# A change to a kernel

A Trainium2 kernel in raw Bass. Each change is traced through the code before it is run; then its result is given, and at the end why.

## The inputs

From the reference program:

~~~python
kernel_name = 'mk_decoder_postln_d1_seqx_r8_2a934d'
~~~

The reference program's inputs, by name, type and shape:

~~~text
x: float32 [2, 256, 512]
ctx_4096: float32 [2, 512, 512]
L0_attn_Wq: float32 [512, 512]
L0_attn_bq: float32 [512]
L0_attn_Wk: float32 [512, 512]
L0_attn_bk: float32 [512]
L0_attn_Wv: float32 [512, 512]
L0_attn_bv: float32 [512]
L0_attn_Wo: float32 [512, 512]
L0_attn_bo: float32 [512]
L0_xattn_Wq_w: float32 [512, 512]
L0_xattn_Wq_b: float32 [512]
L0_xattn_Wk_w: float32 [512, 512]
L0_xattn_Wk_b: float32 [512]
L0_xattn_fn_w: float32 [512]
L0_xattn_qn_w: float32 [512]
L0_xattn_kn_w: float32 [512]
L0_ffn_w_gate: float32 [256, 512]
L0_ffn_s_wgate: float32 [256]
L0_ffn_w_up: float32 [256, 512]
L0_ffn_s_wup: float32 [256]
L0_ffn_w_down: float32 [512, 256]
L0_ffn_s_wdown: float32 [512]
L0_ffn_inv_gate: float32 [512]
L0_ffn_inv_up: float32 [512]
L0_ffn_inv_inter: float32 [256]
~~~

## The kernel

This version passes the check below. Parts that the changes do not touch are left out, as marked.

~~~python
import math
from contextlib import ExitStack
import concourse.bass as bass
from concourse import mybir
from concourse.alu_op_type import AluOpType as ALU
ACT = mybir.ActivationFunctionType
F32 = mybir.dt.float32
F32R = mybir.dt.float32r
BF16 = mybir.dt.bfloat16
AX = mybir.AxisListType.X
P = 128
B, L, D = 2, 256, 512
T = B * L
S = 512
H, HD = 32, 16
I = 256
KC = D // P
TT = T // P
ST = S // P
GH = P // HD
NG = B * KC
DUOS = GH // 2
VW = HD + 1
SR = 3 * HD
QMAX = 127.0
LIMIT = 10.0
MAGIC = 1.5 * 2.0 ** 23
MASKED = -3.0e38
ATT_SCALE = HD ** -0.5
def decoder_block(nc, a, out):
    KB, BASE = 1024, 16512
    pe, act, dve, pool = nc.tensor, nc.scalar, nc.vector, nc.gpsimd
    with ExitStack() as ctx:
        def at(name, kb, shape, dt, parts=P):
            return nc.alloc_sbuf_tensor_at(name, [parts] + shape, dt, offset=BASE + int(kb * KB))
        def sem(name):
            return ctx.enter_context(nc.semaphore(name))
        x_hl = at("x_hl", 0, [2, KC, T], F32R)
        attnT_hl = at("attnT_hl", 0, [2, KC, T], F32R)
        wq_hl = at("wq_hl", 16, [2, KC, D], F32R)
        wo_hl = at("wo_hl", 16, [2, KC, D], F32R)
        wk_hl = at("wk_hl", 32, [2, KC, D], F32R)
        xwq_hl = at("xwq_hl", 32, [2, KC, D], F32R)
        wv_hl = at("wv_hl", 48, [2, KC, D], F32R)
# ... lines 45 to 48 left out
        xwk_hl = at("xwk_hl", 112, [2, KC, D], F32R)
        down_hl = at("down_hl", 112, [2, I // P, D], F32R)
        invB = at("invB", 120, [2, D], F32)
# ... lines 52 to 61 left out
        keys = at("keys", 179.5, [2, D], F32)
# ... lines 63 to 76 left out
        cols = at("cols", 205, [12], F32)
        nmax = at("nmax", 205.125, [2, 2 * GH], F32)
        inviB = at("inviB", 205.5, [I], F32)
        raw = {name: at(f"{name}_raw", kb + 8, [KC, D], F32)
               for name, kb in (("x", 0), ("wq", 16), ("wk", 32), ("wv", 48), ("xwk", 112), ("ctx0", 96), ("wo", 16),
                                ("xwq", 32), ("ctx1", 120), ("gu", 96))}
        raw["down"] = at("down_raw", 112 + 4, [I // P, D], F32)
        free_col = [0]
        def col(n=1):
# ... lines 86 to 92 stand in the diff
        logs = [col(4) for _ in range(2)]
        def tail_tile(t, a_kb, b_kb, c_kb):
            return dict(
                x2T=at(f"x2T{t}", a_kb, [2, KC, P], F32R), qT=at(f"qT{t}", a_kb, [2, KC, P], F32R),
                probT=at(f"probT{t}", a_kb, [KC, P], F32), xs=at(f"xs{t}", a_kb, [2, D], F32),
                quT=at(f"quT{t}", a_kb, [2 * KC, P], F32R), qiT=at(f"qiT{t}", a_kb, [I // P, P], F32R),
                qrow=at(f"qrow{t}", b_kb, [D], F32), prob=at(f"prob{t}", b_kb, [D], F32),
                q_gu=at(f"q_gu{t}", b_kb, [2, D], BF16), gate=at(f"gate{t}", b_kb, [I], F32),
                up=at(f"up{t}", b_kb + 1, [I], F32), y=at(f"y{t}", b_kb, [D], F32),
                x3b=at(f"x3b{t}", c_kb, [D], BF16), inter=at(f"inter{t}", c_kb, [I], BF16),
                qi=at(f"qi{t}", c_kb + 0.5, [I], BF16), eg=at(f"eg{t}", c_kb + 1, [I], F32),
                x=x_res[:, t, :], bn=col(6), mv=col(2), rstd=col(), qss=col(), rqs=col(), nm=col(), nb=col(),
                den=col(), rd=col(), am=col(2), sc=col(2), iv=col(2), ai=col(), si=col(), ii=col())
        tl = [tail_tile(0, 183.5, 179.5, 197.5), tail_tile(1, 187.5, 181.5, 195.5),
              tail_tile(2, 153.5, 161.5, 165.5), tail_tile(3, 157.5, 163.5, 167.5)]
        bank = [ctx.enter_context(nc.psum_tensor(f"bank{i}", [P, 512], F32)) for i in range(8)]
        mxa, mxb, sca, scb, pvb = bank[:5]
        HH = GH // 2
        q_dram = nc.dram_tensor("q_dram", [KC, 2, 3, HD, HH, T], F32, kind="Internal").ap()
# ... lines 112 to 119 stand in the diff
        split_hi, split_lo = sem("split_hi"), sem("split_lo")
        xwk_hi, xwk_lo = sem("xwk_hi"), sem("xwk_lo")
        prep_hi, prep_lo = sem("prep_hi"), sem("prep_lo")
        ctx_norm, fn_ready = sem("ctx_norm"), sem("fn_ready")
        qk_hi, qk_lo, v_ready = sem("qk_hi"), sem("qk_lo"), sem("v_ready")
# ... lines 125 to 127 left out
        mx_ready, mx_taken = sem("mx_ready"), sem("mx_taken")
        maxT_hi, maxT_lo = sem("maxT_hi"), sem("maxT_lo")
        sc_ready, sc_taken, pt_masked = sem("sc_ready"), sem("sc_taken"), sem("pt_masked")
        pv_ready, attn_ready = sem("pv_ready"), sem("attn_ready")
        attnT_hi, attnT_lo = sem("attnT_hi"), sem("attnT_lo")
        keys_biased, keys_rms, keys_ready = sem("keys_biased"), sem("keys_rms"), sem("keys_ready")
        keysT_hi, keysT_lo = sem("keysT_hi"), sem("keysT_lo")
# ... lines 135 to 141 stand in the diff
                                 "pT", "av", "quT", "gu", "qiT", "down"])
        taken = {"qk": qk_lo, "v": v_ready, "maxT": maxT_lo, "keys": keys_biased, "keysT": keysT_lo,
# ... lines 144 to 155 stand in the diff
        AHEAD = DUOS + 2
        STEPS = NG * DUOS
        before = {s: [] for s in range(STEPS)}
        among = {s: [] for s in range(STEPS)}
        for n in range(1, B * ST):
            among[2 * n - 1].append(("keys_", n))
            among[2 * n].append(("keys", n))
# ... lines 163 to 188 stand in the diff
            if d == 2 and g + 1 < NG:
                schedule.append(("maxT", g + 1))
            if s:
                schedule.append(("pv", s - 1))
            if s + AHEAD < STEPS:
                schedule.append(("qm", s + AHEAD))
# ... lines 195 to 221 stand in the diff
            return flat.rearrange("p (k t) -> p k t", t=P)
# ... lines 223 to 232 stand in the diff
        prep_tile = {"ctx0": ctx_hl[0], "ctx1": ctx_hl[1], "wo": parts(wo_hl), "xwq": parts(xwq_hl),
                     "gu": parts(gu_hl), "down": parts(down_hl)}
        block = ctx.enter_context(nc.Block())
        @block.sync
        def _(sp):
            def load(name, dst, src):
# ... lines 239 to 249 stand in the diff
                sp.wait_ge(qk_lo, n + 1)
                pair, third = ((0, 2), (1, 0))[n % 2]
                for half in range(2):
                    rows = slice(64 * half, 64 * half + 64)
                    parts = (q_dram, k_dram)[n % 2][n // 2, half].rearrange("s r h t -> (r h) s t")
                    sp.dma_start(parts[:, pair:pair + 2], f32(qk_hl[rows, n % 2])).then_inc(scratch_written[n], 16)
                    sp.dma_start(parts[:, third], f32(qk_hl[rows, n % 2, 0])).then_inc(scratch_written[n], 16)
            def load_stacks(g):
                b, c, slot = g // KC, g % KC, g % 3
                if g >= 3:
                    sp.wait_ge(sc_ready, DUOS * (g - 2))
                for e, (stack, dram) in enumerate(((q_stack, q_dram), (k_stack, k_dram))):
                    if b == 0:
                        sp.wait_ge(scratch_written[2 * c + e], 64)
                    for half in range(2):
                        src = dram[c, half].rearrange("s r h t -> (s r) h t")
                        sp.dma_start(f32(stack[64 * half:64 * half + SR, slot]), src[:, :, b * L:(b + 1) * L])\
                          .then_inc(stack_loaded[slot], 16)
            def load_max(g):
                sp.wait_ge(maxT_lo, g + 1)
                for half in range(2):
                    for part in range(2):
                        p0 = 64 * half + SR + part
                        sp.dma_start(f32(q_stack[p0:p0 + 1, g % 3]).rearrange("o h (q t) -> o (h q) t", q=2),
                                     f32(mT_hl[GH * half:GH * (half + 1), part, :])).then_inc(max_loaded[g % 3], 16)
            sp.wait_ge(consts_ready, 1)
# ... lines 276 to 287 left out
            write_scratch(5)
            load_max(0)
            load_stacks(2)
            write_scratch(6)
            load("ctxr1", fn[:, ST:], a["ctx_rows"][1])
# ... lines 293 to 311 stand in the diff
                    sp.wait_ge(filled["keys"], B * ST)
                    load("x_rows", x_res[:], a["x_rows"])
                    load("down", raw["down"][:], a["w_down"])
                    sp.wait_ge(keys_biased, B * ST)
                    load_row("knw", knwB[:], "kn_w")
                    for dst, name in ((invB[:, 0], "inv_gate"), (invB[:, 1], "inv_up"), (swdB[:], "s_down"),
                                      (swB[:, 0], "s_gate"), (swB[:, 1], "s_up")):
                        load_row("ffn_scales", dst, name)
                    load_row("inv_inter", inviB[:], "inv_inter")
            for t in range(TT):
                sp.wait_ge(t_ready["y"], t + 1)
                sp.dma_start(out[:, t], tl[t]["y"][:]).then_inc(stored[t], 16)
            for t in range(TT):
# ... lines 325 to 338 stand in the diff
                    ins = pe.transpose(bk[:, k * P:(k + 1) * P], src[:, k * P:(k + 1) * P], one)
                ins.then_inc(done, 1)
            def query_max(n):
                g, d = n // DUOS, n % DUOS
                slot = g % 3
# ... lines 344 to 347 left out
                if n:
                    pe.wait_ge(mx_taken, n)
                for e in range(2):
                    p0, i = stack_place(d, e)
                    for qt, dst in ((1, mxa[:, e * L:(e + 1) * L]), (0, mxb[:, e * P:(e + 1) * P])):
# ... lines 353 to 355 left out
                        ins = pe.matmul(dst[:, qt * P:width], ident_b[:], mask_b[:], start=False, stop=True)
                ins.then_inc(mx_ready, 1)
            def key_scores(n):
# ... lines 359 to 364 left out
                for e in range(2):
                    p0, i = stack_place(d, e)
                    for kt, dst in ((0, sca[:, e * L:(e + 1) * L]), (1, scb[:, e * P:(e + 1) * P])):
                        ins = pe.matmul(dst, k_stack[p0:p0 + SR + 2, slot, i, kt * P:(kt + 1) * P],
                                        q_stack[p0:p0 + SR + 2, slot, i, kt * P:L], start=True, stop=True)
                ins.then_inc(sc_ready, 1)
            def mix_values(n):
# ... lines 372 to 379 left out
                for e in range(2):
# ... lines 381 to 385 left out
                    ins = pe.matmul(sums[:, 1, h], w[:, 1], v[1], start=False, stop=True)
                ins.then_inc(pv_ready, 1)
            for kind, n in schedule:
# ... lines 389 to 394 left out
                if (kind, n) not in bank_of:
                    continue
                bk, done = bank_of[kind, n], filled.get(kind)
                if bank_free[kind, n]:
                    pe.wait_ge(*bank_free[kind, n])
                b, q = n // (TT // B), tl[n % TT]
# ... lines 401 to 410 stand in the diff
                elif kind in ("keys_", "keys"):
                    cb, s = n // ST, n % ST
                    if kind == "keys_" and n == 0:
                        pe.wait_ge(xwk_lo, 1)
# ... lines 415 to 421 stand in the diff
                    pe.wait_ge(keys_ready, n + 1)
                    transposes(bk, keys[:, n % 2], ident[:], KC, done)
# ... lines 424 to 435 stand in the diff
                elif kind == "xq":
                    pe.wait_ge(t_ready["x2T_lo"], n + 1)
                    if n == 0:
                        pe.wait_ge(prep_lo, prep_turn["xwq", KC - 1])
                    split_product(bk[:], lambda s, k: q["x2T"][:, s, k, :],
                                  lambda m, k: xwq_hl[:, m, k, :]).then_inc(done, 1)
# ... lines 442 to 444 left out
                elif kind == "sc":
                    pe.wait_ge(t_ready["qT_lo"], n + 1)
                    if n == 0:
                        pe.wait_ge(keysT_lo, B * ST)
                    split_product(bk[:], lambda s, k: q["qT"][:, s, k, :],
                                  lambda m, k: KT_hl[:, m, k, b * S:(b + 1) * S]).then_inc(done, 1)
                elif kind == "pT":
                    pe.wait_ge(t_ready["prob"], n + 1)
                    transposes(bk, q["prob"], ident[:], KC, done)
                elif kind == "av":
                    pe.wait_ge(t_ready["probT"], n + 1)
                    if n == 0:
                        pe.wait_ge(fn_ready, B * ST)
                    for k in range(ST):
                        ins = pe.matmul(bk[:], q["probT"][:, k, :], fn[:, b * ST + k, :], start=(k == 0), stop=(k == ST - 1))
# ... lines 460 to 465 stand in the diff
                    if n == 0:
                        pe.wait_ge(prep_lo, prep_turn["gu", KC - 1])
                    for which in range(2):
                        cs = slice(which * I, (which + 1) * I)
                        for i, (part, k) in enumerate((part, k) for part in range(2) for k in range(KC)):
                            ins = pe.matmul(bk[:, cs], q["quT"][:, which * KC + k, :], gu_hl[:, part, k, cs],
                                            start=(i == 0), stop=(i == 2 * KC - 1))
                    ins.then_inc(done, 1)
                elif kind == "qiT":
                    pe.wait_ge(t_ready["qi"], n + 1)
                    transposes(bk[:].bitcast(BF16), q["qi"][:], ident_b[:], I // P, done)
                elif kind == "down":
                    pe.wait_ge(t_ready["qiT"], n + 1)
                    if n == 0:
                        pe.wait_ge(prep_lo, prep_turn["down", I // P - 1])
                    for i, (part, k) in enumerate((part, k) for part in range(2) for k in range(I // P)):
                        ins = pe.matmul(bk[:], q["qiT"][:, k, :], down_hl[:, part, k, :],
                                        start=(i == 0), stop=(i == 2 * (I // P) - 1))
                    ins.then_inc(done, 1)
        @block.scalar
        def _(_act):
            steps = [0]
            roots = [0]
            def own(ins):
                steps[0] += 1
                ins.then_inc(act_step, 1)
                act.wait_ge(act_step, steps[0])
            def rsqrt(dst, src, scale, eps, bias=0.0):
                roots[0] += 1
                log = logs[roots[0] % 2][:, 0:src.shape[1]]
                own(act.activation(log, src, ACT.Ln, scale=scale, bias=eps))
                return act.activation(dst, log, ACT.Exp, scale=-0.5, bias=bias)
# ... lines 498 to 506 stand in the diff
            for kind, n in schedule:
                if kind in filled:
                    act.wait_ge(filled[kind], n + 1)
                    bk = bank_of[kind, n]
                if kind == "xwk":
                    act.wait_ge(loaded["xwk"], 16)
                    for k in range(KC):
                        ins = act.activation(xwk_hl[:, 0, k, :], raw["xwk"][:, k, :], ACT.Identity,
                                             scale=cols[:, 8 + k:9 + k])
                    ins.then_inc(xwk_hi, 1)
                elif kind == "prep":
                    name, k = n
                    if k == 0:
                        act.wait_ge(loaded[name], 16)
# ... lines 521 to 524 left out
                elif kind == "ctxsq":
# ... lines 526 to 529 left out
                    if s == ST - 1:
                        cs = slice(cb * ST, (cb + 1) * ST)
                        rsqrt(ctx_rms[:, cs], ctx_ss[:, cs], 1.0 / D, eps_rms).then_inc(ctx_norm, 1)
                elif kind == "qk":
                    if n >= 2:
                        act.wait_ge(scratch_written[n - 2], 64)
                    c0 = (n % 2) * KC + n // 2
                    high(qk_hl[:, n % 2, 0, :], bk[:], qk_hi, bias=cols[:, c0:c0 + 1])
                elif kind == "maxT":
                    if n:
                        act.wait_ge(max_loaded[(n - 1) % 3], 64 * ((n - 1) // 3 + 1))
                    high(mT_hl[:, 0, :], bk[0:2 * GH, 0:P], maxT_hi)
                elif kind == "ks":
                    act.wait_ge(sc_ready, n + 1)
                    if n >= 3:
                        act.wait_ge(pv_ready, n - 2)
                    act.activation(PT[:, n % 3, 0:3:2].rearrange("p k e t -> p e k t"),
# ... lines 547 to 553 stand in the diff
                elif kind == "keysT":
                    high(KT_hl[:, 0, :, n * P:(n + 1) * P], by_chunk(bk[:]), keysT_hi)
# ... lines 556 to 562 stand in the diff
                    which = {"o": "2", "av": "3", "down": "4"}[kind]
                    act.wait_ge(t_ready["var" + which], n + 1)
                    rsqrt(q["rstd"], q["mv"][:, 1:2], 1.0, eps_ln).then_inc(t_ready["rstd" + which], 1)
                elif kind == "x2T":
                    high(q["x2T"][:, 0], by_chunk(bk[:]), t_ready["x2T_hi"])
                elif kind == "xq":
                    act.wait_ge(t_ready["qrow"], n + 1)
                    own(act.activation(junk[:], q["qrow"][:], ACT.Square, accum_out=q["qss"]))
                    rsqrt(q["rqs"], q["qss"], 1.0 / D, eps_rms, ln_scale).then_inc(t_ready["rqs"], 1)
                elif kind == "qT":
                    high(q["qT"][:, 0], by_chunk(bk[:]), t_ready["qT_hi"])
                elif kind == "prob":
                    act.wait_ge(t_ready["nb"], n + 1)
                    act.activation(q["prob"][:], bank_of["sc", n][:], ACT.Exp, scale=q["rqs"], bias=q["nb"],
                                   accum_out=q["den"]).then_inc(t_ready["prob"], 1)
                elif kind == "pT":
                    high(q["probT"][:], by_chunk(bk[:]), t_ready["probT"])
                elif kind == "x3":
                    act.wait_ge(t_ready["x3"], n + 1)
                    if n == 0:
                        act.wait_ge(t_ready["x_bo"], TT)
                        act.wait_ge(fn_ready, B * ST)
# ... lines 585 to 587 left out
                elif kind == "gu":
                    act.wait_ge(t_ready["gate"], n + 1)
                    act.activation(q["eg"][:], q["gate"][:], ACT.Exp, scale=-1.0).then_inc(t_ready["eg"], 1)
                elif kind == "qiT":
                    high(q["qiT"][:], by_chunk(bk[:, 0:P].bitcast(BF16)), t_ready["qiT"])
        @block.vector
        def _(_dve):
            steps = [0]
            def own(ins):
                steps[0] += 1
# ... lines 598 to 603 stand in the diff
                dve.wait_ge(ready, count)
                dve.tensor_tensor(dst, src, f32(hi), ALU.subtract).then_inc(done, 1)
            def row_stats(which, n, src):
                own(dve.bn_stats(tl[n]["bn"], src))
                dve.bn_aggr(tl[n]["mv"], tl[n]["bn"]).then_inc(t_ready["var" + which], 1)
# ... lines 609 to 626 stand in the diff
                    dve.wait_ge(xwk_hi, 1)
                    dve.wait_ge(loaded["cols"], 16)
                    for k in range(KC):
                        ins = dve.scalar_tensor_tensor(xwk_hl[:, 1, k, :], raw["xwk"][:, k, :], cols[:, 8 + k:9 + k],
                                                       f32(xwk_hl[:, 0, k, :]), ALU.mult, ALU.subtract)
                    ins.then_inc(xwk_lo, 1)
                elif kind == "fn":
                    if n == 0:
                        dve.wait_ge(loaded["fnw"], 16)
                    dve.wait_ge(ctx_norm, n // ST + 1)
                    dve.scalar_tensor_tensor(fn[:, n, :], fn[:, n, :], ctx_rms[:, n:n + 1], fnwB[:],
                                             ALU.mult, ALU.mult).then_inc(fn_ready, 1)
                elif kind == "qk":
                    c0 = (n % 2) * KC + n // 2
                    dve.wait_ge(qk_hi, n + 1)
                    dve.scalar_tensor_tensor(qk_hl[:, n % 2, 1, :], bank_of["qk", n][:], cols[:, c0:c0 + 1],
                                             f32(qk_hl[:, n % 2, 0, :]), ALU.add, ALU.subtract).then_inc(qk_lo, 1)
# ... lines 644 to 649 left out
                elif kind == "qm":
                    g, d = n // DUOS, n % DUOS
                    dve.wait_ge(mx_ready, n + 1)
                    dst = nmax[:, g % 2, 4 * d:4 * d + 4].rearrange("p (e q) -> p e q", q=2)
# ... lines 654 to 671 left out
                elif kind == "keys":
                    if n == 0:
                        dve.wait_ge(loaded["xbk"], 16)
                    if n % ST == 0:
                        dve.wait_ge(ctx_norm, n // ST + 1)
                    if n >= 2:
                        dve.wait_ge(filled["keysT"], n - 1)
                    dve.wait_ge(filled["keys"], n + 1)
                    dve.scalar_tensor_tensor(keys[:, n % 2], bank_of["keys", n][:], ctx_rms[:, n:n + 1], xbkB[:],
                                             ALU.mult, ALU.add).then_inc(keys_biased, 1)
                elif kind == "keysn":
                    dve.wait_ge(keys_rms, n + 1)
                    dve.tensor_scalar(keys[:, n % 2], keys[:, n % 2], key_rms[:, n:n + 1], None, ALU.mult)\
                       .then_inc(keys_ready, 1)
# ... lines 686 to 692 stand in the diff
                    dve.wait_ge(filled[kind], n + 1)
                    dve.wait_ge(t_ready["x_bo"], n + 1)
                    dve.tensor_tensor(x, bank_of[kind, n][:], x, ALU.add).then_inc(t_ready["x1"], 1)
                    dve.wait_ge(t_ready["x1"], n + 1)
                    row_stats("2", n, x)
                elif kind == "x2":
                    normalise("2", n, x, x).then_inc(t_ready["x2"], 1)
# ... lines 700 to 702 left out
                elif kind == "xq":
                    if n == 0:
                        dve.wait_ge(loaded["xbq"], 16)
                    dve.wait_ge(filled[kind], n + 1)
                    dve.tensor_tensor(q["qrow"][:], bank_of[kind, n][:], xbqB[:], ALU.add).then_inc(t_ready["qrow"], 1)
# ... lines 708 to 710 left out
                elif kind == "sc":
                    dve.wait_ge(filled[kind], n + 1)
                    own(dve.tensor_reduce(q["nm"], bank_of[kind, n][:], AX, ALU.max, negate=True))
                    dve.wait_ge(t_ready["rqs"], n + 1)
                    dve.tensor_tensor(q["nb"], q["nm"], q["rqs"], ALU.mult).then_inc(t_ready["nb"], 1)
                elif kind == "pT":
                    dve.wait_ge(t_ready["prob"], n + 1)
                    own(dve.reciprocal(q["rd"], q["den"]))
                elif kind == "av":
                    dve.wait_ge(filled[kind], n + 1)
                    dve.scalar_tensor_tensor(x, bank_of[kind, n][:], q["rd"], x, ALU.mult, ALU.add)\
                       .then_inc(t_ready["x_av"], 1)
                    dve.wait_ge(t_ready["x_av"], n + 1)
# ... lines 724 to 738 stand in the diff
                    dve.scalar_tensor_tensor(q["gate"][:], bk[:, 0:I], q["sc"][:, 0:1], swB[:, 0], ALU.mult, ALU.mult)\
# ... lines 740 to 758 stand in the diff
                    dve.scalar_tensor_tensor(y, bank_of[kind, n][:], q["si"], swdB[:], ALU.mult, ALU.mult)\
                       .then_inc(t_ready["y_scaled"], 1)
                    dve.wait_ge(t_ready["y_scaled"], n + 1)
                    own(dve.tensor_tensor(y, y, x, ALU.add))
                    row_stats("4", n, y)
# ... lines 764 to 766 left out
        def _(_pool):
            steps = [0]
            def own(ins):
                steps[0] += 1
                ins.then_inc(pool_step, 1)
                pool.wait_ge(pool_step, steps[0])
# ... lines 773 to 782 left out
            for kind, n in schedule:
                if kind == "prep":
                    (hi, lo), k = prep_tile[n[0]], n[1]
                    pool.wait_ge(prep_hi, prep_turn[n])
                    pool.tensor_tensor(lo[:, k, :], raw[n[0]][:, k, :], f32(hi[:, k, :]), ALU.subtract).then_inc(prep_lo, 1)
                elif kind == "ks":
                    pool.wait_ge(sc_taken, n + 1)
# ... lines 790 to 792 left out
                elif kind == "x_bo":
                    if n == 0:
                        pool.wait_ge(loaded["x_rows"], 16)
                        pool.wait_ge(loaded["bo"], 16)
                    pool.tensor_tensor(x_res[:, n, :], x_res[:, n, :], boB[:], ALU.add).then_inc(t_ready["x_bo"], 1)
                elif kind == "kw":
                    pool.wait_ge(loaded["qnw"], 16)
                    pool.wait_ge(loaded["knw"], 16)
                    pool.tensor_tensor(qkwB[:], qkwB[:], knwB[:], ALU.mult).then_inc(t_ready["kw"], 1)
                    pool.wait_ge(t_ready["kw"], 1)
                elif kind == "xq":
# ... lines 804 to 814 stand in the diff
           L0_ffn_s_wdown, L0_ffn_inv_gate, L0_ffn_inv_up, L0_ffn_inv_inter):
    import numpy as np
    import concourse.bacc as bacc
    from concourse.bass_utils import run_bass_kernel_spmd
# ... lines 819 to 852 left out
~~~

## The check

Each version is built for the chip and then run in the instruction-level simulator with its race detector on. The run must end, and the outputs must be finite and agree with the reference within bounds. A version can fail by a data race, a semaphore race, a deadlock, NaN or inf, wrong values, a read of memory that it has not written, or a refusal by the build. The simulator fills memory that was never written with NaN and refuses most reads of bytes that still belong to an earlier tile. The race detector takes semaphore waits and drains, with what follows from them, as order. Queue order serves between TensorE's matmuls and transposes, except in the row-tile case below; on another engine it does not order a compute instruction's write after an earlier compute instruction's read, whatever the distance. It also counts as data races, when nothing orders them, two engines on one PSUM bank and 32-partition quadrant, reads included; two matmuls from different row tiles of one tiling mode into one bank and quadrant; and two Pool instructions in which different Q7 cores both read or both write the same 16 partitions, the cores being counted from each operand's start partition. A wait on an engine's compute instruction covers its earlier compute instructions. Most reads of SBUF or PSUM bytes last written under another tensor's name are refused, padding included.

## Change 1, to the kernel above

~~~diff
--- before.py
+++ after.py
@@ -86,7 +86,7 @@
             c = free_col[0]
             free_col[0] += n
             return st[:, c:c + n]
-        eps_ln, eps_rms, ln_scale = col(), col(), col()
+        eps_ln, eps_rms, ln_scale, minus_magic = col(), col(), col(), col()
         ctx_ss, ctx_rms = col(B * ST), col(B * ST)
         key_ss, key_rms = col(B * ST), col(B * ST)
         rden = col(2 * GH)
@@ -112,8 +112,10 @@
         k_dram = nc.dram_tensor("k_dram", [KC, 2, 3, HD, HH, T], F32, kind="Internal").ap()
         def sems(prefix, names):
             return {n: sem(f"{prefix}_{n}") for n in names}
-        SPLITS = ["x0", "wq0", "x1", "wq1", "wk0", "wk1", "wv0", "wv1"]
-        loaded = sems("loaded", SPLITS + ["cols", "bv", "xwk", "ctx0", "ctxr0", "xwq", "ctxr1", "ctx1", "wo", "gu",
+        SPLITS = [(name, k, k + 1) for k in range(KC) for name in ("x", "wq")]
+        SPLITS += [(name, k, k + 2) for name in ("wk", "wv") for k in (0, 2)]
+        split_turn = {(name, k): i + 1 for i, (name, k0, k1) in enumerate(SPLITS) for k in range(k0, k1)}
+        loaded = sems("loaded", ["x", "wq", "wk", "wv"] + ["cols", "bv", "xwk", "ctx0", "ctxr0", "xwq", "ctxr1", "ctx1", "wo", "gu",
                                           "down", "x_rows", "bo", "xbq", "xbk", "fnw", "qnw", "knw", "ffn_scales",
                                           "inv_inter"])
         consts_ready, eps_ready = sem("consts_ready"), sem("eps_ready")
@@ -135,7 +137,7 @@
         act_step, dve_step, pool_step = sem("act_step"), sem("dve_step"), sem("pool_step")
         t_ready = sems("tail", ["x_bo", "kw", "x1", "var2", "rstd2", "x2", "x2T_hi", "x2T_lo", "qrow",
                                 "rqs", "qw", "qT_hi", "qT_lo", "nb", "prob", "probT", "x_av", "var3", "rstd3", "x3",
-                                "x3b", "xs_up", "quant", "quT", "gate", "up", "eg", "qi", "qiT", "y_scaled", "var4",
+                                "x3b", "xs_up", "rounded", "quant", "quant_up", "quT", "gate", "up", "eg", "gate_up", "qi", "qiT", "y_scaled", "var4",
                                 "rstd4", "y"])
         stored = [sem(f"stored{t}") for t in range(TT)]
         filled = sems("filled", ["qk", "v", "maxT", "keys", "keysT", "attnT", "o", "x2T", "xq", "qT", "sc",
@@ -144,12 +146,13 @@
                  "attnT": attnT_lo, "o": t_ready["x1"], "x2T": t_ready["x2T_lo"], "xq": t_ready["qrow"],
                  "qT": t_ready["qT_lo"], "sc": t_ready["prob"], "pT": t_ready["probT"], "av": t_ready["x_av"],
                  "quT": t_ready["quT"], "gu": t_ready["up"], "qiT": t_ready["qiT"], "down": t_ready["y_scaled"]}
-        def tail_step(r, t):
-            before, among = [([], ["o"]), (["x2"], ["x2T"]), ([], ["xq"]), ([], ["qT"]), ([], ["sc"]),
-                             (["prob"], ["pT"]), ([], ["av"]), (["x3"], ["scale"]), (["quant"], ["quT"]), ([], ["gu"]),
-                             (["silu"], ["qiT"]), ([], ["down"]), (["y"], [])][r]
-            return [(u, t) for u in before], [(u, t) for u in among]
-        TAIL_STEPS = 13
+        TAIL = [([], ["o"]), (["x2"], ["x2T"]), ([], ["xq"]), ([], ["qT"]), ([], ["sc"]), (["prob"], ["pT"]),
+                ([], ["av"]), (["x3"], ["scale"]), (["quant"], []), ([], ["quT"]), ([], ["gu"]), (["silu"], ["clip"]),
+                ([], ["qiT"]), ([], ["down"]), (["y"], [])]
+        JOINT = ("scale", "quant", "silu", "clip")
+        def tail_step(r, tiles):
+            return [[(u, tiles) for u in part if u in JOINT] + [(u, t) for u in part if u not in JOINT for t in tiles]
+                    for part in TAIL[r]]
         PREPS = [(name, k) for name in ("ctx0", "ctx1", "wo", "xwq", "gu") for k in range(KC)]
         PREPS += [("down", k) for k in range(I // P)]
         prep_turn = {p: i + 1 for i, p in enumerate(PREPS)}
@@ -163,26 +166,32 @@
         for n in range(B * ST):
             before[2 * n + 2].append(("keysn", n))
             among[2 * n + 2].insert(0, ("keysT", n))
+            among[2 * n + 1].insert(0, ("keysq", n))
         among[0].append(("qk", 7))
         for n in range(ST):
             among[n + 3].append(("ctxsq", ST + n))
             among[n].append(("fn", n))
             among[n + 9].append(("fn", ST + n))
-            among[16 + n // 2].append(("x_bo", n))
-        for i, s in enumerate([3, 4, 5, 6] + [7, 8, 9, 10] + [11, 12, 13, 14] + [15, 16, 17, 18] + [19, 20]):
+            among[15 + n // 2].append(("x_bo", n))
+        for i, s in enumerate([4, 5, 6, 6] + [7, 8, 9, 10] + [11, 12, 13, 14] + [15, 16, 17, 18] + [19, 20]):
             among[s].append(("prep", PREPS[KC + i]))
         among[16].append(("kw", 0))
-        FIRST = STEPS // B + 2
+        FIRST, late = STEPS // B + 1, []
         for t in range(TT // B):
-            for r in range(TAIL_STEPS):
-                bef, amo = tail_step(r, t)
-                before[FIRST + t + r if FIRST + t + r < STEPS else STEPS - 1] += bef
-                among[FIRST + t + r if FIRST + t + r < STEPS else STEPS - 1] += amo
+            for r in range(len(TAIL)):
+                bef, amo = tail_step(r, (t,))
+                if FIRST + t + r < STEPS:
+                    before[FIRST + t + r] += bef
+                    among[FIRST + t + r] += amo
+                else:
+                    late += bef + amo
+        for t in range(TT // B, TT):
+            among[STEPS - TT + t].append(("o_", t))
         c0 = [("prep", ("ctx0", k)) for k in range(KC)]
-        schedule = [("qk", 0), ("qk", 1), ("qk", 2), ("qk", 3), ("v", 0), ("xwk", 0), ("v", 1), ("qm", 0), ("v", 2),
-                    ("qm", 1), ("v", 3), ("qm", 2), c0[0], c0[1], ("qk", 4), ("qm", 3), c0[2], c0[3], ("qk", 5),
-                    ("maxT", 0), ("ctxsq", 0), ("ctxsq", 1), ("ctxsq", 2), ("ctxsq", 3), ("qm", 4), ("keys_", 0),
-                    ("keys", 0), ("qm", 5), ("qk", 6)]
+        schedule = [("qk", 0), ("qk", 1), ("qk", 2), ("qk", 3), ("v", 0), ("v", 1), ("v", 2), ("v", 3), ("xwk", 0),
+                    ("qm", 0), ("qk", 4), ("qm", 1), c0[0], c0[1], ("qk", 5), ("qm", 2), c0[2], c0[3], ("keys_", 0),
+                    ("qm", 3), ("maxT", 0), ("ctxsq", 0), ("ctxsq", 1), ("ctxsq", 2), ("ctxsq", 3), ("keys", 0),
+                    ("qm", 4), ("qk", 6), ("qm", 5)]
         for s in range(STEPS):
             g, d = s // DUOS, s % DUOS
             schedule += before[s] + [("ks", s)]
@@ -195,27 +204,32 @@
             if d == 1 and g:
                 schedule.append(("attnT", g - 1))
             schedule += among[s]
-        schedule += [("pv", STEPS - 1), ("attnT", NG - 1)]
+        schedule += [("pv", STEPS - 1), ("attnT", NG - 1)] + late
         tail_start = len(schedule)
-        for r in range(TAIL_STEPS):
-            steps = [tail_step(r, t) for t in range(TT // B, TT)]
-            for part in range(2):
-                for st_units in steps:
-                    schedule += st_units[part]
+        for r in range(len(TAIL)):
+            for part in tail_step(r, tuple(range(TT // B, TT))):
+                schedule += part
         LIN = 3
         bank_of, bank_free, user, turn = {}, {}, {}, 0
         for i, u in enumerate(schedule):
+            kind, n = u
             if i == tail_start:
-                user |= {0: (mx_taken, STEPS), 1: (mx_taken, STEPS), 2: (sc_taken, STEPS), 3: (sc_taken, STEPS),
-                         4: (attn_ready, NG)}
-                turn = 0
-            if u[0] == "keys":
-                bank_of[u], bank_free[u] = bank_of["keys_", u[1]], None
-            elif u[0] in filled or u[0] == "keys_":
-                b = 8 - LIN + turn % LIN if i < tail_start else turn % 8
+                user |= {2: (sc_taken, STEPS), 3: (sc_taken, STEPS), 4: (attn_ready, NG)}
+                turn = 2
+            if ("open", u) in bank_of:
+                bank_of[u], bank_free[u] = bank_of["open", u], None
+            elif kind in filled or kind in ("keys_", "o_"):
+                if kind == "o_":
+                    b = n % 2
+                    user[b] = (mx_taken, STEPS)
+                else:
+                    b = 8 - LIN + turn % LIN if i < tail_start else turn % 8
+                    turn += 1
+                whole = kind.rstrip("_")
                 bank_of[u], bank_free[u] = bank[b], user.get(b)
-                user[b] = (taken[u[0].rstrip("_")], u[1] + 1)
-                turn += 1
+                user[b] = (taken[whole], n + 1)
+                if whole != kind:
+                    bank_of["open", (whole, n)] = bank[b]
         def f32(tile):
             return tile.bitcast(F32)
         def by_chunk(flat):
@@ -223,10 +237,9 @@
         def stack_place(d, e):
             h = 2 * d + e
             return 64 * (h // DUOS), h % DUOS
-        def half_of(name):
-            tile = {"x": x_hl, "wq": wq_hl, "wk": wk_hl, "wv": wv_hl}[name[:-1]]
-            ks = slice(2 * int(name[-1]), 2 * int(name[-1]) + 2)
-            return tile[:, 0, ks, :], tile[:, 1, ks, :], raw[name[:-1]][:, ks, :]
+        def piece(name, k0, k1):
+            tile = {"x": x_hl, "wq": wq_hl, "wk": wk_hl, "wv": wv_hl}[name]
+            return tile[:, 0, k0:k1, :], tile[:, 1, k0:k1, :], raw[name][:, k0:k1, :]
         def parts(tile):
             return tile[:, 0], tile[:, 1]
         ctx_hl = (parts(ctx0_hl), (ctx1_hi[:], ctx1_lo[:]))
@@ -239,11 +252,9 @@
                 sp.dma_start(dst, src).then_inc(loaded[name], 16)
             def load_row(name, tile, key):
                 load(name, tile, a[key].partition_broadcast(P))
-            for name in SPLITS:
-                half = int(name[-1])
-                src = a["x_cols" if name[:-1] == "x" else name[:-1]]
-                load(name, half_of(name)[2], src[:, 2 * half:2 * half + 2, :])
-                if name == "wq1":
+            for name, k0, k1 in SPLITS:
+                load(name, piece(name, k0, k1)[2], a["x_cols" if name == "x" else name][:, k0:k1, :])
+                if (name, k1) == ("wq", KC):
                     load("cols", cols[:], a["columns"])
             load_row("bv", bvB[:], "bv")
             def write_scratch(n):
@@ -293,19 +304,20 @@
             write_scratch(7)
             load_row("bo", boB[:], "bo")
             load_row("xbq", xbqB[:], "xbq")
-            load("ctx1", raw["ctx1"][:], a["ctx_cols"][1])
-            sp.wait_ge(filled["qk"], 2 * KC)
-            load("wo", raw["wo"][:], a["wo"])
             for g in range(NG):
                 if g and g + 2 < NG:
                     load_stacks(g + 2)
                 if g + 1 < NG:
                     load_max(g + 1)
                 if g == 0:
+                    load("ctx1", raw["ctx1"][:], a["ctx_cols"][1])
+                    sp.wait_ge(filled["qk"], 2 * KC)
+                    load("wo", raw["wo"][:], a["wo"])
+                if g == 1:
                     load("xwq", raw["xwq"][:], a["xwq"])
-                if g == 1:
                     sp.wait_ge(v_ready, TT)
                     load_row("qnw", qkwB[:], "qn_w")
+                if g == 2:
                     sp.wait_ge(filled["keys"], ST)
                     load("gu", raw["gu"][:], a["w_gate_up"])
                 if g == 3:
@@ -325,14 +337,13 @@
                 sp.wait_ge(stored[t], 16)
         @block.tensor
         def _(_pe):
-            def split_product(dst, stationary, moving, half_ready=None, halves=(0, 1)):
-                for half in halves:
-                    if half_ready:
-                        pe.wait_ge(split_lo, half_ready[half])
+            def split_product(dst, stationary, moving, weight=None, chunks=range(KC)):
+                for k in chunks:
+                    if weight:
+                        pe.wait_ge(split_lo, split_turn[weight, k])
                     for s, m in ((0, 0), (0, 1), (1, 0)):
-                        for k in (2 * half, 2 * half + 1):
-                            ins = pe.matmul(dst, stationary(s, k), moving(m, k), start=(half, s, m, k) == (0, 0, 0, 0),
-                                            stop=(half, s, k) == (1, 1, KC - 1))
+                        ins = pe.matmul(dst, stationary(s, k), moving(m, k), start=(k, s, m) == (0, 0, 0),
+                                        stop=(k, s) == (KC - 1, 1))
                 return ins
             def transposes(bk, src, one, n, done):
                 for k in range(n):
@@ -401,10 +412,10 @@
                 if kind == "qk":
                     c, w = n // 2, (wq_hl, wk_hl)[n % 2]
                     split_product(bk[:], lambda s, k: w[:, s, k, c * P:(c + 1) * P], lambda m, k: x_hl[:, m, k, :],
-                                  ((2, 4), (5, 6))[n] if c == 0 else None).then_inc(done, 1)
+                                  ("wq", "wk")[n] if c == 0 else None).then_inc(done, 1)
                 elif kind == "v":
                     split_product(bk[:], lambda s, k: x_hl[:, s, k, n * P:(n + 1) * P], lambda m, k: wv_hl[:, m, k, :],
-                                  (7, 8) if n == 0 else None).then_inc(done, 1)
+                                  "wv" if n == 0 else None).then_inc(done, 1)
                 elif kind == "maxT":
                     pe.wait_ge(mx_taken, DUOS * (n + 1))
                     pe.transpose(bk[0:2 * GH, 0:P], nmax[:, n % 2, :], ident[:]).then_inc(done, 1)
@@ -415,7 +426,7 @@
                     if kind == "keys_" and s == 0:
                         pe.wait_ge(prep_lo, prep_turn[f"ctx{cb}", KC - 1])
                     ins = split_product(bk[:], lambda p, k: ctx_hl[cb][p][:, k, s * P:(s + 1) * P],
-                                        lambda m, k: xwk_hl[:, m, k, :], halves=(0,) if kind == "keys_" else (1,))
+                                        lambda m, k: xwk_hl[:, m, k, :], chunks=(0, 1) if kind == "keys_" else (2, 3))
                     if kind == "keys":
                         ins.then_inc(done, 1)
                 elif kind == "keysT":
@@ -424,12 +435,15 @@
                 elif kind == "attnT":
                     pe.wait_ge(attn_ready, n + 1)
                     transposes(bk, attn[:].rearrange("p q t -> p (q t)"), ident[:], 2, done)
-                elif kind == "o":
-                    pe.wait_ge(attnT_lo, KC * (b + 1))
+                elif kind in ("o_", "o"):
+                    chunks = (0, 1, 2) if kind == "o_" else (3,) if b else range(KC)
+                    pe.wait_ge(attnT_lo, KC * b + chunks[-1] + 1)
                     if n == 0:
                         pe.wait_ge(prep_lo, prep_turn["wo", KC - 1])
-                    split_product(bk[:], lambda s, k: attnT_hl[:, s, k, n * P:(n + 1) * P],
-                                  lambda m, k: wo_hl[:, m, k, :]).then_inc(done, 1)
+                    ins = split_product(bk[:], lambda s, k: attnT_hl[:, s, k, n * P:(n + 1) * P],
+                                        lambda m, k: wo_hl[:, m, k, :], chunks=chunks)
+                    if kind == "o":
+                        ins.then_inc(done, 1)
                 elif kind == "x2T":
                     pe.wait_ge(t_ready["x2"], n + 1)
                     transposes(bk, q["x"], ident[:], KC, done)
@@ -460,6 +474,7 @@
                     ins.then_inc(done, 1)
                 elif kind == "quT":
                     pe.wait_ge(t_ready["quant"], n + 1)
+                    pe.wait_ge(t_ready["quant_up"], n + 1)
                     transposes(bk[:].bitcast(BF16), q["q_gu"][:].rearrange("p a d -> p (a d)"), ident_b[:], 2 * KC, done)
                 elif kind == "gu":
                     pe.wait_ge(t_ready["quT"], n + 1)
@@ -498,9 +513,11 @@
             def high(dst, src, done, **kw):
                 act.activation(dst, src, ACT.Identity, **kw).then_inc(done, 1)
             act.preload_act_table_set("natural_log_exp_and_others")
-            for name in SPLITS:
-                hi, _, whole = half_of(name)
-                act.wait_ge(loaded[name], 16)
+            pieces = dict.fromkeys(loaded, 0)
+            for name, k0, k1 in SPLITS:
+                hi, _, whole = piece(name, k0, k1)
+                pieces[name] += 1
+                act.wait_ge(loaded[name], 16 * pieces[name])
                 high(hi, whole, split_hi)
             act.wait_ge(loaded["cols"], 16)
             act.wait_ge(eps_ready, 1)
@@ -547,7 +564,7 @@
                                    sca[:].rearrange("p (e k t) -> p e k t", e=2, k=2), ACT.Exp, scale=ATT_SCALE)
                     act.activation(PT[:, n % 3, 1], scb[:, 0:2 * P].rearrange("p (e t) -> p e t", e=2),
                                    ACT.Exp, scale=ATT_SCALE).then_inc(sc_taken, 1)
-                elif kind == "keys":
+                elif kind == "keysq":
                     act.wait_ge(keys_biased, n + 1)
                     own(act.activation(junk[:], keys[:, n % 2], ACT.Square, accum_out=key_ss[:, n:n + 1]))
                     rsqrt(key_rms[:, n:n + 1], key_ss[:, n:n + 1], 1.0 / D, eps_rms).then_inc(keys_rms, 1)
@@ -556,7 +573,12 @@
                 elif kind == "attnT":
                     b, c = n // KC, n % KC
                     high(attnT_hl[:, 0, c, b * L:(b + 1) * L], bk[:, 0:L], attnT_hi)
-                if kind == "prep" or n not in range(TT):
+                if kind == "quant":
+                    for t in n:
+                        act.wait_ge(t_ready["rounded"], t + 1)
+                        act.activation(tl[t]["q_gu"][:, 1, :], tl[t]["xs"][:, 1, :], ACT.Identity, bias=minus_magic)\
+                           .then_inc(t_ready["quant_up"], 1)
+                if n not in range(TT):
                     continue
                 q = tl[n]
                 if kind in ("o", "av", "down"):
@@ -598,6 +620,7 @@
                 ins.then_inc(dve_step, 1)
                 dve.wait_ge(dve_step, steps[0])
             dve.memset(eps_ln, 1e-5)
+            dve.memset(minus_magic, -MAGIC)
             dve.memset(eps_rms, 1e-6)
             dve.memset(ln_scale, -0.5 * math.log(D)).then_inc(eps_ready, 1)
             def low(dst, src, hi, ready, count, done):
@@ -609,18 +632,16 @@
             def normalise(which, n, dst, src):
                 dve.wait_ge(t_ready["rstd" + which], n + 1)
                 return dve.tensor_scalar(dst, src, tl[n]["mv"][:, 0:1], tl[n]["rstd"], ALU.subtract, ALU.mult)
-            def scales(src, am, sc, iv):
-                own(dve.tensor_reduce(am, src, AX, ALU.max, apply_absolute_value=True))
-                own(dve.tensor_scalar(sc, am, 1.0 / QMAX, 1e-8, ALU.mult, ALU.max))
-                own(dve.reciprocal(iv, sc))
-            def quantise(src, n, iv, dst):
-                for i in range(n):
-                    ins = dve.tensor_scalar(src[:, i], src[:, i], iv[:, i:i + 1], QMAX, ALU.mult, ALU.min)
+            def each(step, cases):
+                for case in cases:
+                    ins = step(*case)
                 own(ins)
-                own(dve.tensor_scalar(src, src, -QMAX, MAGIC, ALU.max, ALU.add))
-                return dve.tensor_scalar(dst, src, MAGIC, None, ALU.subtract)
-            for i, name in enumerate(SPLITS):
-                hi, lo, whole = half_of(name)
+            def scales(cases):
+                each(lambda src, am, sc, iv: dve.tensor_reduce(am, src, AX, ALU.max, apply_absolute_value=True), cases)
+                each(lambda src, am, sc, iv: dve.tensor_scalar(sc, am, 1.0 / QMAX, 1e-8, ALU.mult, ALU.max), cases)
+                each(lambda src, am, sc, iv: dve.reciprocal(iv, sc), cases)
+            for i, (name, k0, k1) in enumerate(SPLITS):
+                hi, lo, whole = piece(name, k0, k1)
                 low(lo, whole, hi, split_hi, i + 1, split_lo)
             for kind, n in schedule:
                 if kind == "xwk":
@@ -686,7 +707,51 @@
                 elif kind == "keysT":
                     cs = slice(n * P, (n + 1) * P)
                     low(KT_hl[:, 1, :, cs], by_chunk(bank_of["keysT", n][:]), KT_hl[:, 0, :, cs], keysT_hi, n + 1, keysT_lo)
-                if kind == "prep" or n not in range(TT):
+                if kind in JOINT:
+                    tiles = [tl[t] for t in n]
+                if kind == "scale":
+                    if 0 in n:
+                        dve.wait_ge(loaded["ffn_scales"], 80)
+                    for t in n:
+                        dve.wait_ge(t_ready["x3b"], t + 1)
+                        ins = dve.tensor_tensor(tl[t]["xs"][:, 0, :], tl[t]["x3b"][:], invB[:, 0, :], ALU.mult)
+                    own(ins)
+                    dve.wait_ge(t_ready["xs_up"], n[-1] + 1)
+                    scales([(q["xs"][:], q["am"], q["sc"], q["iv"]) for q in tiles])
+                elif kind == "quant":
+                    each(lambda q, i: dve.tensor_scalar(q["xs"][:, i], q["xs"][:, i], q["iv"][:, i:i + 1], QMAX,
+                                                        ALU.mult, ALU.min), [(q, i) for q in tiles for i in range(2)])
+                    for q in tiles:
+                        dve.tensor_scalar(q["xs"][:], q["xs"][:], -QMAX, MAGIC, ALU.max, ALU.add)\
+                           .then_inc(t_ready["rounded"], 1)
+                    for t in n:
+                        dve.wait_ge(t_ready["rounded"], t + 1)
+                        dve.tensor_scalar(tl[t]["q_gu"][:, 0, :], tl[t]["xs"][:, 0, :], MAGIC, None, ALU.subtract)\
+                           .then_inc(t_ready["quant"], 1)
+                elif kind == "silu":
+                    for t in n:
+                        dve.wait_ge(t_ready["eg"], t + 1)
+                        ins = dve.tensor_scalar(tl[t]["eg"][:], tl[t]["eg"][:], 1.0, None, ALU.add)
+                    own(ins)
+                    each(lambda q: dve.reciprocal(q["eg"][:], q["eg"][:]), [(q,) for q in tiles])
+                    for t in n:
+                        dve.wait_ge(t_ready["gate_up"], t + 1)
+                        ins = dve.tensor_tensor(tl[t]["gate"][:], tl[t]["up"][:], tl[t]["eg"][:], ALU.mult)
+                    own(ins)
+                elif kind == "clip":
+                    each(lambda q: dve.tensor_scalar(q["inter"][:], q["gate"][:], LIMIT, -LIMIT, ALU.min, ALU.max),
+                         [(q,) for q in tiles])
+                    if 0 in n:
+                        dve.wait_ge(loaded["inv_inter"], 16)
+                    each(lambda q: dve.tensor_tensor(q["gate"][:], q["inter"][:], inviB[:], ALU.mult), [(q,) for q in tiles])
+                    scales([(q["gate"][:], q["ai"], q["si"], q["ii"]) for q in tiles])
+                    each(lambda q: dve.tensor_scalar(q["gate"][:], q["gate"][:], q["ii"], QMAX, ALU.mult, ALU.min),
+                         [(q,) for q in tiles])
+                    each(lambda q: dve.tensor_scalar(q["gate"][:], q["gate"][:], -QMAX, MAGIC, ALU.max, ALU.add),
+                         [(q,) for q in tiles])
+                    for q in tiles:
+                        dve.tensor_scalar(q["qi"][:], q["gate"][:], MAGIC, None, ALU.subtract).then_inc(t_ready["qi"], 1)
+                if n not in range(TT):
                     continue
                 q, x = tl[n], tl[n]["x"]
                 if kind == "o":
@@ -724,15 +789,6 @@
                     row_stats("3", n, x)
                 elif kind == "x3":
                     normalise("3", n, x, x).then_inc(t_ready["x3"], 1)
-                elif kind == "scale":
-                    if n == 0:
-                        dve.wait_ge(loaded["ffn_scales"], 80)
-                    dve.wait_ge(t_ready["x3b"], n + 1)
-                    own(dve.tensor_tensor(q["xs"][:, 0, :], q["x3b"][:], invB[:, 0, :], ALU.mult))
-                    dve.wait_ge(t_ready["xs_up"], n + 1)
-                    scales(q["xs"][:], q["am"], q["sc"], q["iv"])
-                elif kind == "quant":
-                    quantise(q["xs"][:], 2, q["iv"], q["q_gu"][:]).then_inc(t_ready["quant"], 1)
                 elif kind == "gu":
                     bk = bank_of[kind, n]
                     dve.wait_ge(filled[kind], n + 1)
@@ -740,19 +796,6 @@
                        .then_inc(t_ready["gate"], 1)
                     dve.scalar_tensor_tensor(q["up"][:], bk[:, I:2 * I], q["sc"][:, 1:2], swB[:, 1], ALU.mult, ALU.mult)\
                        .then_inc(t_ready["up"], 1)
-                elif kind == "silu":
-                    gate, eg = q["gate"][:], q["eg"][:]
-                    dve.wait_ge(t_ready["eg"], n + 1)
-                    own(dve.tensor_scalar(eg, eg, 1.0, None, ALU.add))
-                    own(dve.reciprocal(eg, eg))
-                    own(dve.tensor_tensor(gate, gate, eg, ALU.mult))
-                    own(dve.tensor_tensor(gate, gate, q["up"][:], ALU.mult))
-                    own(dve.tensor_scalar(q["inter"][:], gate, LIMIT, -LIMIT, ALU.min, ALU.max))
-                    if n == 0:
-                        dve.wait_ge(loaded["inv_inter"], 16)
-                    own(dve.tensor_tensor(gate, q["inter"][:], inviB[:], ALU.mult))
-                    scales(q["gate"][:].unsqueeze(1), q["ai"], q["si"], q["ii"])
-                    quantise(q["gate"][:].unsqueeze(1), 1, q["ii"], q["qi"][:].unsqueeze(1)).then_inc(t_ready["qi"], 1)
                 elif kind == "down":
                     y = q["y"][:]
                     dve.wait_ge(filled[kind], n + 1)
@@ -804,11 +847,16 @@
                     pool.wait_ge(t_ready["rqs"], n + 1)
                     pool.tensor_tensor(tl[n]["qrow"][:], tl[n]["qrow"][:], qkwB[:], ALU.mult).then_inc(t_ready["qw"], 1)
                 elif kind == "scale":
-                    if n == 0:
+                    if 0 in n:
                         pool.wait_ge(loaded["ffn_scales"], 80)
-                    pool.wait_ge(t_ready["x3b"], n + 1)
-                    pool.tensor_tensor(tl[n]["xs"][:, 1, :], tl[n]["x3b"][:], invB[:, 1, :], ALU.mult)\
-                        .then_inc(t_ready["xs_up"], 1)
+                    for t in n:
+                        pool.wait_ge(t_ready["x3b"], t + 1)
+                        pool.tensor_tensor(tl[t]["xs"][:, 1, :], tl[t]["x3b"][:], invB[:, 1, :], ALU.mult)\
+                            .then_inc(t_ready["xs_up"], 1)
+                elif kind == "gu":
+                    pool.wait_ge(t_ready["up"], n + 1)
+                    pool.tensor_tensor(tl[n]["up"][:], tl[n]["gate"][:], tl[n]["up"][:], ALU.mult)\
+                        .then_inc(t_ready["gate_up"], 1)
 def kernel(x, ctx_4096, L0_attn_Wq, L0_attn_bq, L0_attn_Wk, L0_attn_bk, L0_attn_Wv, L0_attn_bv, L0_attn_Wo,
            L0_attn_bo, L0_xattn_Wq_w, L0_xattn_Wq_b, L0_xattn_Wk_w, L0_xattn_Wk_b, L0_xattn_fn_w, L0_xattn_qn_w,
            L0_xattn_kn_w, L0_ffn_w_gate, L0_ffn_s_wgate, L0_ffn_w_up, L0_ffn_s_wup, L0_ffn_w_down,
~~~

### Trace

1. Diff, in order.
- Columns: `minus_magic` takes one more column of `st`.
- `SPLITS` becomes 12 pieces (x and wq in four, wk and wv in two). `loaded` now has one semaphore each for x, wq, wk and wv, where it had one per piece.
- `t_ready` gains `rounded`, `quant_up`, `gate_up`.
- The tail grows to 15 steps with joint units. `keysq`, `o_` and `late` enter the schedule, and the prelude is reordered.
- Bank allocation handles an open accumulation; `o_` goes to banks 0 and 1.
- SP: split loads by piece; ctx1, wo, xwq, qnw and gu move later.
- PE: chunked `split_product`, split `o`, and a second wait in `quT`.
- ACT: piecewise waits, `keysq`, and half of `q_gu`.
- DVE: joint scale, quant, silu, clip. Pool: looped scale and a new product in `gu`.

2. Split loads, issue side. SP runs `for name, k0, k1 in SPLITS: load(...)`, where `load` is `sp.dma_start(dst, src).then_inc(loaded[name], 16)`. The order is x[0:1], wq[0:1], x[1:2], wq[1:2], x[2:3], wq[2:3], x[3:4], wq[3:4], cols, wk[0:2], wk[2:4], wv[0:2], wv[2:4]. No SP wait stands between them, so the four x DMAs can be in flight together, all incrementing one semaphore to a total of 64.

3. Split loads, wait side. ACT runs `pieces[name] += 1` and `act.wait_ge(loaded[name], 16 * pieces[name])`. The x waits are 16, 32, 48, 64, those for wq the same; wk and wv wait for 16 and 32. Which increments make up the first 16? Each DMA spreads over up to 16 DMA engines, each adding 1 when its share has landed. The Trainium skill's DMA page says completion is not FIFO per issuing engine. It also says two in-flight DMAs on one semaphore let a wait for 16·(k+1) pass on the later DMA's increments. So `loaded["x"] >= 16` can be met by 12 from piece 0 and 4 from piece 1, and ACT then reads `raw["x"][:, 0:1]` early.

4. Does anything order x[1:2] behind ACT's first wait? SP has no wait in that loop, and the interposed wq DMA is not a completion wait. Only the last wait of each name, 64 or 32, is exact. Other shared DMA semaphores printed here differ: `ffn_scales` is waited for at its full 80 and `scratch_written[n]` at its full 64. `stack_loaded[slot]` is refilled only after `sp.wait_ge(sc_ready, DUOS * (g - 2))`. The removed code had `loaded` names x0 and x1 apart. The suspicion stands: a wait that different increments can meet.

5. Turns of the split. `split_turn` gives x k → 2k+1, wq k → 2k+2, wk 9, 9, 10, 10 and wv 11, 11, 12, 12. DVE's `low` waits `split_hi >= i+1` and raises `split_lo` in the same order. For qk 0, chunk k waits 2k+2, which covers x k too. These counts agree.

6. Open banks in the prelude. Turns mod 3 give qk0 to qk3 banks 5, 6, 7, 5; v0 to v3 6, 7, 5, 6; qk4 7; qk5 5; `keys_` 0 bank 6; maxT0 7; qk6 5. `keys` 0 reuses bank 6 without a turn. The next user, qk7 in `among[0]`, waits `keys_biased >= 1`, after the group has closed and been read.

7. Split `o`. STEPS is 32, so `o_` 2 and 3 stand at s = 30 and 31 in banks 0 and 1 and wait `mx_taken >= 32`. The last qm is issued at s = 25, so that is met. They wait `attnT_lo >= 7`; attnT 6 is scheduled at s = 29. The closing `o` uses chunk 3, waits 8, has start false, and stops at k = 3, s = 1. The tail starts with turn 2, so x2T takes banks 2 and 3 and cannot clobber the open sums. sc takes 0 and 1 later, after `x1`.

8. Tail timing. FIRST is 17; `o` of tile 0 needs `attnT_lo >= 4`, and attnT 3 is appended at s = 17 ahead of `among[17]`. Tile 0's r = 14 lands on 31; tile 1's lands on 32 and goes to `late`, before `tail_start`.

9. Moved loads. ctx1 follows `load_max(1)`, which needs maxT 1 at s = 2; its prep comes at s = 4. wo needs qk 7 from `among[0]` and is prepared from s = 7. xwq follows `load_max(2)` (s = 6), prep at 11. gu follows `load_max(3)` (s = 10), prep at 15. x_rows waits for keys 7 at s = 14, and `x_bo` is at 15. No cycle is visible. SP lines 276 to 287 are left out, so the prelude's other loads cannot be traced fully.

10. Quantiser. DVE writes `xs` and raises `rounded`; ACT waits `rounded >= t+1` and writes `q_gu[:, 1]` with bias `minus_magic`. That column is set before the memset that raises `eps_ready`, on which ACT waits. The subtraction is exact in fp32. PE waits both `quant` and `quant_up`, so both halves are ordered.

11. SiLU. Pool waits `up >= n+1`, which covers `gate`, and writes `up` in place from SBUF operands. ACT's `eg` only reads `gate`. DVE overwrites `gate` after waiting for `eg` and `gate_up`, so both earlier readers are finished. In `each`, only the last instruction increments `dve_step`, and a wait on it covers the earlier ones.

12. `keysq`. ACT waits `keys_biased >= n+1` at s = 2n+1, and `keysn` comes at 2n+2 waiting `keys_rms`. Refilling the buffer for n+2 waits `filled["keysT"]`, which follows `keysn`. This closes. The `st` width is left out, so the one extra column cannot be checked.

13. Weighing. The scheduling, bank and joint-unit changes hold where the lines are printed. The shared `loaded` semaphores do not: intermediate waits of 16, 32 and 48 on concurrently running DMAs are ambiguous on every schedule and occur at the start of the kernel. The forecast is a semaphore race at ACT's first split waits. Stale x or weight data would be its consequence rather than the first report. The remaining chance of a pass rests on the detector treating one queue's DMAs as completing in order.

Verdict before the run: it fails with a semaphore race (chance of passing: 13 in 100).

### Result

The version failed with a semaphore race.

~~~text
SemaphoreRace: Activation (I-1853) waits for semaphore $100 loaded_x >= 16, which can be met by SP (I-169) (incremented it to 16) and also by SP (I-175) (incremented it to 64): on hardware the wait may pass after either.
~~~

## Trying a fix

Step 3 found it: Activation I-1853 waits `loaded_x` >= 16, which SP's I-169 (to 16) or I-175 (to 64) can meet. `wq`, `wk` and `wv` share the slip. Each of the 12 pieces needs its own semaphore; waiting for full totals would undo the piecewise start.

~~~diff
--- before.py
+++ after.py
@@ -116,5 +116,5 @@
         SPLITS += [(name, k, k + 2) for name in ("wk", "wv") for k in (0, 2)]
         split_turn = {(name, k): i + 1 for i, (name, k0, k1) in enumerate(SPLITS) for k in range(k0, k1)}
-        loaded = sems("loaded", ["x", "wq", "wk", "wv"] + ["cols", "bv", "xwk", "ctx0", "ctxr0", "xwq", "ctxr1", "ctx1", "wo", "gu",
+        loaded = sems("loaded", [f"{name}{k0}" for name, k0, _ in SPLITS] + ["cols", "bv", "xwk", "ctx0", "ctxr0", "xwq", "ctxr1", "ctx1", "wo", "gu",
                                           "down", "x_rows", "bo", "xbq", "xbk", "fnw", "qnw", "knw", "ffn_scales",
                                           "inv_inter"])
@@ -254,5 +254,5 @@
                 load(name, tile, a[key].partition_broadcast(P))
             for name, k0, k1 in SPLITS:
-                load(name, piece(name, k0, k1)[2], a["x_cols" if name == "x" else name][:, k0:k1, :])
+                load(f"{name}{k0}", piece(name, k0, k1)[2], a["x_cols" if name == "x" else name][:, k0:k1, :])
                 if (name, k1) == ("wq", KC):
                     load("cols", cols[:], a["columns"])
@@ -514,9 +514,7 @@
                 act.activation(dst, src, ACT.Identity, **kw).then_inc(done, 1)
             act.preload_act_table_set("natural_log_exp_and_others")
-            pieces = dict.fromkeys(loaded, 0)
             for name, k0, k1 in SPLITS:
                 hi, _, whole = piece(name, k0, k1)
-                pieces[name] += 1
-                act.wait_ge(loaded[name], 16 * pieces[name])
+                act.wait_ge(loaded[f"{name}{k0}"], 16)
                 high(hi, whole, split_hi)
             act.wait_ge(loaded["cols"], 16)
~~~

Each piece's semaphore now has one DMA and one wait for its full 16, so no other load can meet it; DVE and PE still follow through `split_hi` and `split_lo`. The cost is eight more semaphores, which should fit. The first report came at the kernel's start, so a later fault in the moved loads, open banks or joint tail could still be hidden; the trace found none, but some lines are left out. Chance of passing: 77 in 100.

The patched version passed the check.

The pass confirms the cause and the repair of the piece loads; the patched version was not run on a chip. The patch cures the fault: each of the twelve pieces has one DMA on its own semaphore and a wait for that DMA's full count. It adds no order between loads and keeps the piecewise start, at the price of eight more semaphores. Waiting for each name's total in ACT's loop was another place to mend, but would give up that start.

## Why change 1 failed

The deciding rule is that, among several DMAs on one semaphore, an increment which a wait did not count is safe only when it is ordered after the wait or after the increments that the wait counted. The later piece loads were ordered after neither; the Trainium skill's DMA page says the same of DMAs in flight on one semaphore. Before the change each half had its own entry in `loaded`, which protected these lines.

A run on a chip could go wrong too: the page reports partitions read stale after such an early pass on trn2. ACT could then form `high(hi, whole, split_hi)` from bytes not yet loaded (not run).

The trace in hindsight. The forecast was right. Step 3 decided it, with step 4 showing that no SP wait separates the pieces; the wait counts of step 3 and step 4's remark that the last wait of each name is exact hold. The message also settles the doubt in step 13 whether the detector takes one queue's DMAs as completing in order: it does not. One remark in step 1 is false: the load of qnw does not move later, since it stays under `if g == 1:` with the same loads issued ahead of it as before; nothing in the forecast rests on it. Step 9 rested partly on left-out SP lines and step 12 left the `st` width open; the patched version keeps those parts of the change and passed, so the check raised nothing there.

To carry over. When several DMAs increment one semaphore, as after a load is split, check for each wait below the total that every increment it does not count is ordered after that wait or after the increments that it counts. Where neither holds, order the later DMA behind the wait, give each DMA its own semaphore, or wait for the full total.
